# A change to a kernel

A Trainium2 kernel in raw Bass. Each change is traced through the code before it is run; then its result is given, and at the end why.

## The inputs

The reference program's inputs, by name, type and shape:

~~~text
x: float32 [2, 1024, 256]
ctx_512: float32 [2, 77, 128]
g_xattn: float32 [2]
g_ffn: float32 [2]
L0_xattn_Wq: float32 [256, 256]
L0_xattn_bq: float32 [256]
L0_xattn_Wk: float32 [128, 256]
L0_xattn_bk: float32 [256]
L0_xattn_Wv: float32 [128, 256]
L0_xattn_bv: float32 [256]
L0_ffn_w1: float32 [256, 1024]
L0_ffn_b1: float32 [1024]
L0_ffn_w2: float32 [1024, 256]
L0_ffn_b2: float32 [256]
L1_xattn_Wq: float32 [256, 256]
L1_xattn_bq: float32 [256]
L1_xattn_Wk: float32 [128, 256]
L1_xattn_bk: float32 [256]
L1_xattn_Wv: float32 [128, 256]
L1_xattn_bv: float32 [256]
L1_xattn_Wo: float32 [256, 256]
L1_xattn_bo: float32 [256]
L1_ffn_wg: float32 [256, 8]
L1_ffn_w1: float32 [8, 256, 1024]
L1_ffn_b1: float32 [8, 1024]
L1_ffn_w2: float32 [8, 1024, 256]
L1_ffn_b2: float32 [8, 256]
~~~

## The kernel

This version passes the check below. Parts that the changes do not touch are left out, as marked.

~~~python
from contextlib import ExitStack
import concourse.bass as bass
from concourse import mybir
F32 = mybir.dt.float32
F32R = mybir.dt.float32r
BF16 = mybir.dt.bfloat16
I32 = mybir.dt.int32
U32 = mybir.dt.uint32
ALU = mybir.AluOpType
ACT = mybir.ActivationFunctionType
AX_X = mybir.AxisListType.X
P = 128
GRID8 = 1.5 * 2.0 ** 15
GRID0 = 1.5 * 2.0 ** 23
STEP = 0.25
STEP_UNITS = 64
LN_EPS = 1e-5
GATE_EPS = 1e-9
ORDER = [0, 1, 2, 3, 5, 6, 7, 8, 4, 9]
ROUNDS = ([(0, c) for c in range(4)] + [(1, c) for c in range(4)]
          + [(2, 0), (2, 1), (2, 2), (3, 0), (2, 3), (3, 1), (3, 2), (3, 3), (3, 4)])
PIECES = [(0, 4), (4, 4), (8, 4), (12, 2), (14, 2)]
APPLY_AT, TURN_AT, COLUMNS_AT = {7: 0, 11: 1, 14: 2}, {8: 0, 12: 1, 15: 2, 16: 3}, {9: 0, 13: 1, 16: 2, 17: 3}
LAG, LAG_B = 3, 4
def bcast(ap, shape):
    return ap.to_broadcast(shape)
def flamingo_gated_two_layers(nc, x, ctx_512, g_xattn, g_ffn,
                              Wq0, bq0, Wk0, bk0, Wv0, bv0, w1_0, b1_0, w2_0, b2_0,
                              Wq1, bq1, Wk1, bk1, Wv1, bv1, Wo1, bo1, wg, w1, b1, w2, b2, out):
    B, S, D = x.shape
    KEYS, CD = ctx_512.shape[1:]
    FF = w1_0.shape[1]
    NE = wg.shape[1]
    TOK = B * S
    NT = TOK // P
    NC = NT // 4
    KD = D // P
    PAIRS = FF // (2 * P)
    HEADS, HD = 16, D // 16
    HH = HEADS // KD
    HK = HH * KEYS
    KJ = -(-HK // P)
    CAP = 2 * TOK // NE
    SLOT_TILES = NE * CAP // P
    KP = KEYS + 1
    NB_PAIRS = NC * PAIRS
    RING = 2 * PAIRS
    NS = 8
    assert CD == P and KD == 2 and CAP == 512 and NT == 16 and NE == 8
    xf = x.rearrange("b s d -> (b s) d").rearrange("(t p) d -> p t d", p=P)
    out_rows = out.rearrange("b s d -> (b s) d")
    out_tiles = out_rows.rearrange("(t p) d -> p t d", p=P)
    normed_rows = nc.dram_tensor("normed_rows", [TOK, D], F32).ap()
    normed_tiles = normed_rows.rearrange("(t p) d -> p t d", p=P)
    with ExitStack() as ctx:
        def sb(name, shape, dt=F32):
            return ctx.enter_context(nc.sbuf_tensor(name, shape, dt))
        def sem(name):
            return ctx.enter_context(nc.semaphore(name))
# ... lines 60 to 66 left out
        hT_hi = sb("hT_hi", [P, 4, 2, 512], F32R)
        hT_lo = sb("hT_lo", [P, 4, 2, 512], F32R)
# ... lines 69 to 79 left out
        NBR = 8 + 8 * NE + 8
# ... lines 81 to 94 left out
        slot_gate = sb("slot_gate", [P, SLOT_TILES])
        src_idx = sb("src_idx", [P, SLOT_TILES], I32)
        dst_idx = sb("dst_idx", [P, SLOT_TILES], I32)
        PS = ctx.enter_context(nc.psum_tensor("PS", [P, 8, 512], F32))
        B1_0, B1, BK0, BQ0, BQ1, BK1 = 0, 8, 8 + 8 * NE, 10 + 8 * NE, 12 + 8 * NE, 14 + 8 * NE
        def view(a, *shape):
            n = 1
            for s in shape:
                n *= s
            v = tmp[:, a:a + n]
            names = " ".join(f"d{i}" for i in range(len(shape)))
            if len(shape) == 1:
                return v
            return v.rearrange(f"p ({names}) -> p {names}", **{f"d{i}": s for i, s in enumerate(shape)})
        at = [0]
        def take(*shape):
            n = 1
            for s in shape:
                n *= s
            v = view(at[0], *shape)
            at[0] += n
            return v
# ... lines 117 to 158 left out
        def small_take(*shape):
            n = 1
            for d in shape:
                n *= d
            v = view(r_at[0], *shape)
            r_at[0] += n
            return v
# ... lines 166 to 197 left out
        b2e_bc = kv[:, 0:NE * D].rearrange("p (e d) -> p e d", e=NE)
        tg_unit = small[:, 19:20]
        pick_row = w_hi[:, 5, :, :, :].rearrange("p a b c -> p (a b c)").rearrange("p (r n) -> p r n", n=P)
        bias_hl, bias_hi = w_hi[:, 6, 0, 0, 0:P], w_hi[:, 6, 0, 1, 0:P]
        gD = view(0, 2, 2, 512)
        yD = view(2048, 2, 4, D)
        tD = view(4096, 4, D)
        T = PS[:, 0:2, :]
        H = PS[:, 2:6, :].rearrange("p (s f) n -> p s f n", s=2)
        O = PS[:, 6:8, :].rearrange("p b (t d) -> p (b t) d", d=D)
        ST = PS[0:KP, 2, :]
        SA = PS[:, 3, 0:4 * KEYS].rearrange("p (t n) -> p t n", t=4)
        ATA = PS[:, 2, :]
        SC = PS[:, 2:5, :]
        AT0, AT1, PV = PS[:, 5, :], PS[:, 6, :], PS[:, 7, 0:2 * (P + HH)]
        LG = PS[:, 1, 0:4 * NE].rearrange("p (t e) -> p t e", t=4)
        def score_set(i):
            return [pair for pair in (i, 3 + i, 6 + i) if pair < HEADS // 2]
        x_loaded = [sem(f"x_loaded{c}") for c in range(NC)]
        first_loaded = sem("first_loaded")
        setup_loaded = sem("setup_loaded")
        late_loaded = sem("late_loaded")
        raw_loaded = [sem(f"raw_loaded{s}") for s in range(2)]
        consts_made = sem("consts_made")
        pool_chain = sem("pool_chain")
# ... lines 223 to 256 left out
        hhi_ready = sem("hhi_ready")
        hlo_ready = sem("hlo_ready")
        hT_used = sem("hT_used")
        half_done = sem("half_done")
# ... lines 261 to 298 left out
        sum_ready = sem("sum_ready")
        y_ready = sem("y_ready")
        added = sem("added")
        def round_of(stage, c):
            return ROUNDS.index((stage, c))
        NR = len(ROUNDS)
        def tiles_of(r):
            if r >= NR:
                return 0, 4
            stage, c = ROUNDS[r]
            return PIECES[c] if stage == 3 else (4 * c, 4)
        def saves_before(r):
            return sum(1 for q in range(r % 2, r, 2) if ROUNDS[q][0] == 3)
        def x_ready(eng, stage, c):
            if stage == 0:
                eng.wait_ge(x_loaded[c], 16)
            elif stage == 1:
                eng.wait_ge(x1_ready, 4 * (c + 1))
            elif stage == 2:
                eng.wait_ge(x2_ready, c + 1)
            else:
                eng.wait_ge(x3_ready, PIECES[c][0] + PIECES[c][1])
        def round_used(eng, r):
            s, c = ROUNDS[r] if r < NR else (4, 0)
            if s == 0:
                eng.wait_ge(a_columns, c + 1)
            elif s == 1:
                eng.wait_ge(hid_ready, PAIRS * (c + 1))
            elif s == 2:
                eng.wait_ge(q_ready, c + 1)
            elif s == 3:
                eng.wait_ge(lgT_ready, c + 1)
            else:
                eng.wait_ge(hid_ready, NB_PAIRS + PAIRS * (r - NR + 1))
        block = ctx.enter_context(nc.Block())
        N_FIRST, N_LATER = 9, 11
        @block.sync
        def _(sp):
            def first(dst, src):
                sp.dma_start(dst, src).then_inc(first_loaded, 16)
            def later(dst, src):
                sp.dma_start(dst, src).then_inc(setup_loaded, 16)
            def load_x(c):
                sp.dma_start(xr[:, 4 * c:4 * c + 4, :], xf[:, 4 * c:4 * c + 4, :]).then_inc(x_loaded[c], 16)
            load_x(0)
            first(ctx_sb[0:KEYS, :, :], ctx_512.rearrange("b k d -> k b d"))
            first(wk0_sb, Wk0)
            first(wq0_sb, Wq0.rearrange("(k p) e -> p k e", p=P))
            first(bias_rows[B1_0:B1_0 + 8, :], b1_0.rearrange("(r p) -> r p", p=P))
            first(bias_rows[B1:B1 + 8 * NE, :], b1.rearrange("e (r p) -> (e r) p", p=P))
# ... lines 349 to 380 left out
            def save(d):
                r = round_of(3, d)
                i, n = tiles_of(r)
                sp.wait_ge(x3_ready, i + n)
                sp.dma_start(out_tiles[:, i:i + n, :], xr[:, i:i + n, :]).then_inc(out_init, 16)
                sp.wait_ge(xn_ready, r + 1)
                sp.dma_start(normed_tiles[:, i:i + n, :], xn[:, r % 2, 0:n, :]).then_inc(xn_saved[r % 2], 16)
# ... lines 388 to 403 left out
        def _(pool):
            def link(ins, n=[0]):
                n[0] += 1
                ins.then_inc(pool_chain, 1)
                pool.wait_ge(pool_chain, n[0])
# ... lines 409 to 428 left out
            def power(r):
                pool.wait_ge(var_ready, r + 1)
                n = tiles_of(r)[1]
                pool.tensor_tensor(rstd[:, r % NS, 0:n], ve[:, r % NS, 0:n], minus_half[:, 0:n],
                                   ALU.pow).then_inc(rstd_ready, 1)
            def low_parts(u):
                pool.wait_ge(w_hi_ready, u + 1)
                pool.tensor_tensor(w_lo[:, u % RING, :, :, :].rearrange("p a b c -> p (a b c)"),
                                   w_raw[:, u % 2, :, :, :].rearrange("p a b c -> p (a b c)"),
                                   w_hi[:, u % RING, :, :, :].rearrange("p a b c -> p (a b c)").bitcast(F32),
                                   ALU.subtract).then_inc(w_lo_ready, 1)
            for r in range(3):
                power(r)
            def place_keys():
                pool.wait_ge(a_max, 2)
                pool.wait_ge(setup_sbuf, 4)
                for m in range(KD):
                    for b in range(2):
                        pool.tensor_tensor(Kblk[:, m, b, :].rearrange("p (h k) -> p h k", h=HH),
                                           bcast(KT1[:, m, b, :].unsqueeze(1), [P, HH, KEYS]),
                                           bcast(headmask.unsqueeze(2), [P, HH, KEYS]), ALU.mult).then_inc(keys_placed, 1)
            for c in range(NC):
                low_parts(c)
# ... lines 452 to 455 left out
            power(2 * NC)
            pool.wait_ge(hT_used, NB_PAIRS)
            pool.wait_ge(x2_ready, NC)
            flag = dict(allow_small_or_imprecise_dtypes=True)
# ... lines 460 to 475 left out
            def gather(e):
                if e == 0:
                    pool.wait_ge(idx_ready, 1)
                    for r in (NR, NR + 1):
                        pool.wait_ge(xn_saved[r % 2], 16 * saves_before(r))
                pool.wait_ge(tr_ready, NR + e - 1)
                for j in range(4):
                    a = 4 * e + j
                    pool.indirect_dma_start(xn[:, (NR + e) % 2, j, :], None, normed_rows,
                                            bass.IndirectOffsetOnAxis(ap=src_idx[:, a:a + 1].bitcast(U32), axis=0),
                                            bounds_check=TOK - 1, oob_is_err=False).then_inc(gathered[e % 2][j], 16)
            def scatter(e):
                if e == 0:
                    pool.wait_ge(out_init, 16 * len(PIECES))
                else:
                    pool.wait_ge(added, 64 * e)
                for j in range(4):
                    a = 4 * e + j
                    pool.wait_ge(y_ready, a + 1)
                    pool.indirect_dma_start(out_rows,
                                            bass.IndirectOffsetOnAxis(ap=dst_idx[:, a:a + 1].bitcast(U32), axis=0),
                                            yD[:, e % 2, j, :], None, bounds_check=TOK - 1, oob_is_err=False,
                                            compute_op=ALU.add).then_inc(added, 16)
            gather(0)
            gather(1)
            for e in range(NE):
                if e + 2 < NE:
                    gather(e + 2)
                scatter(e)
            pool.wait_ge(added, 64 * NE)
        @block.scalar
        def _(act):
            def link(ins, n=[0]):
                n[0] += 1
                ins.then_inc(act_chain, 1)
                act.wait_ge(act_chain, n[0])
            def x_hi(r):
                act.wait_ge(tr_ready, r + 1)
                if r >= 2:
                    round_used(act, r - 2)
                n = P * tiles_of(r)[1]
                act.activation(xT_hi[:, r % 2, :, 0:n], T[:, :, 0:n], ACT.Copy).then_inc(xhi_ready, 1)
            def high_parts(u):
                act.wait_ge(raw_loaded[u % 2], 32 * (u // 2 + 1))
                if u >= RING:
                    v = u - RING
                    last = NB_PAIRS if v < PAIRS else NB_PAIRS + v - PAIRS + 1
                    act.wait_ge(hT_used, last)
                if u == RING - 1:
                    act.wait_ge(a_scores, NC)
                act.activation(w_hi[:, u % RING, :, :, :].rearrange("p a b c -> p (a b c)"),
                               w_raw[:, u % 2, :, :, :].rearrange("p a b c -> p (a b c)"),
                               ACT.Copy).then_inc(w_hi_ready, 1)
# ... lines 529 to 548 left out
            def apply(r):
                act.wait_ge(shift_ready, 1 if r < 2 * NC else 2)
                act.wait_ge(tr_ready, r - 1)
                c = ROUNDS[r][1]
                if r >= NC + 3:
                    act.wait_ge(x2_ready, r - NC - 2)
                for i in range(4):
                    ins = act.activation(xn[:, r % 2, i, :], xr[:, 4 * c + i, :], ACT.Identity,
                                         bias=shift_by[:, r % 4, i:i + 1], scale=rstd[:, r % NS, i:i + 1])
                ins.then_inc(xn_ready, 1)
            def to_grid(g):
                act.wait_ge(hid_ready, g + 1)
                if g == 0:
                    act.wait_ge(late_split, 1)
                    act.wait_ge(keys_placed, 4)
                    act.wait_ge(val_copied, KJ)
                if g >= 2:
                    act.wait_ge(weighted, g - 1)
                act.activation(aB[:, g % 2, :, :], H[:, g % 2, :, :], ACT.Identity,
                               bias=small[:, 18:19]).then_inc(grid_ready, 1)
            to_grid(0)
            apply(NC + 1)
            for g in range(NB_PAIRS + 1):
# ... lines 572 to 582 left out
                if g >= 1:
                    k = g - 1
                    act.wait_ge(quant_ready, k + 1)
                    if k >= 4:
                        act.wait_ge(hT_used, k - 3)
                    act.activation(hT_hi[:, k % 4, :, :], hB[:, k % 2, :, :].bitcast(I32), ACT.Copy,
                                   scale=2.0 ** -8).then_inc(hhi_ready, 1)
                if g < NB_PAIRS:
                    if g % PAIRS == 0:
# ... lines 592 to 594 left out
            def copy_queries(c):
                act.wait_ge(q_ready, c + 1)
                for m in range(KD):
                    act.activation(qT[:, m, :], T[:, m, :], ACT.Identity,
                                   bias=biasT[:, BQ1 + m:BQ1 + m + 1]).then_inc(q_copied, 1)
            def copy_logits(c):
                act.wait_ge(lgT_ready, c + 1)
                if c >= 1:
                    act.wait_ge(lg_ready, c)
                n = P * PIECES[c][1]
                act.activation(lgT[0:NE, 0:n], T[0:NE, 0, 0:n], ACT.Copy).then_inc(lgT_copied, 1)
            copy_queries(0)
            for t in range(NT + 2):
# ... lines 608 to 637 left out
                if t < NT:
# ... lines 639 to 642 left out
                    if t == 1:
                        act.wait_ge(hT_used, NB_PAIRS)
                    if t % 2 == 1:
                        high_parts(PAIRS + t // 2)
            copy_logits(3)
            x_hi(round_of(3, 4))
            copy_logits(4)
            act.wait_ge(rt_in, 1)
            act.activation(elog, elog, ACT.Exp).then_inc(rt_exp, 1)
            act.wait_ge(rt_consts, 6)
            act.wait_ge(rt_tile, 1)
            act.activation(sel_tok[:, :, 0, :], onehotA, ACT.Copy, scale=part1).then_inc(rt_sel, 1)
            x_hi(NR)
            act.wait_ge(rt_hot, 5)
            for G in range(NE * PAIRS):
                e, p = divmod(G, PAIRS)
                act.wait_ge(hid_ready, NB_PAIRS + G + 1)
                if G >= 2:
                    act.wait_ge(hlo_ready, NB_PAIRS + G - 1)
                for f in range(2):
                    col = B1 + 8 * e + 2 * p + f
                    act.activation(gD[:, G % 2, f, :], H[:, G % 2, f, :], ACT.Gelu,
                                   bias=biasT[:, col:col + 1]).then_inc(e_gelu, 1)
                if p == 2 and e + 1 < NE:
                    x_hi(NR + e + 1)
                u = 3 * PAIRS + G - LAG - 1
                if 3 * PAIRS <= u < (NE + 1) * PAIRS:
                    high_parts(u)
        @block.vector
        def _(dve):
            marks = [0]
            def mark(ins):
                marks[0] += 1
                ins.then_inc(dve_chain, 1)
                return marks[0]
            def link(ins):
                dve.wait_ge(dve_chain, mark(ins))
# ... lines 680 to 693 left out
            def apply(r):
                dve.wait_ge(rstd_ready, r + 1)
                if r >= 2:
                    dve.wait_ge(tr_ready, r - 1)
                if saves_before(r):
                    dve.wait_ge(xn_saved[r % 2], 16 * saves_before(r))
                first, n = tiles_of(r)
                for i in range(n):
                    ins = dve.tensor_scalar(xn[:, r % 2, i, :], xr[:, first + i, :],
                                            mv[:, r % NS, i, 0:1], rstd[:, r % NS, i:i + 1],
                                            ALU.subtract, ALU.mult)
                ins.then_inc(xn_ready, 1)
            def x_lo(r):
                dve.wait_ge(xhi_ready, r + 1)
                n = P * tiles_of(r)[1]
                dve.tensor_tensor(xT_lo[:, r % 2, :, 0:n], T[:, :, 0:n], xT_hi[:, r % 2, :, 0:n].bitcast(F32),
                                  ALU.subtract).then_inc(xlo_ready, 1)
            link(dve.memset(small[:, 16:17], -GRID8))
            link(dve.memset(small[:, 17:18], STEP - GRID8))
# ... lines 713 to 736 left out
            def rest_of_setup():
                dve.tensor_copy(ctx_rep, bcast(ctxT.unsqueeze(2), [P, 2, HH, KEYS]))
                dve.wait_ge(setup_loaded, 16 * N_LATER)
                dve.wait_ge(setup_psum, 4)
                dve.tensor_tensor(V0[0:KEYS, :, :], PS[0:KEYS, 7, :].rearrange("p (b d) -> p b d", b=2),
                                  bcast(bv0_bc[0:KEYS, :].unsqueeze(1), [KEYS, 2, D]), ALU.add)
                for m in range(KD):
                    ins = dve.tensor_scalar(KT1[:, m, :, :], PS[:, 5, m * 2 * KEYS:(m + 1) * 2 * KEYS]
                                            .rearrange("p (b k) -> p b k", b=2),
                                            biasT[:, BK1 + m:BK1 + m + 1], None, ALU.add)
                ins.then_inc(setup_sbuf, 1)
            def split_first_bias():
                dve.tensor_tensor(pick_row, bcast(ident[:, 0:8].unsqueeze(2), [P, 8, P]),
                                  bcast(ident[:, 32:40].unsqueeze(2), [P, 8, P]), ALU.add)
                dve.tensor_copy(bias_hl[0:8, :], b1_rows[0:8, :])
                link(dve.tensor_copy(bias_hi[32:40, :], b1_rows[32:40, :]))
                dve.tensor_tensor(bias_hl[32:40, :], b1_rows[32:40, :], bias_hi[32:40, :].bitcast(F32),
                                  ALU.subtract).then_inc(bias_split, 1)
            def split_queries():
                dve.tensor_copy(wq_hi[:, :, :], wq1_raw)
                link(dve.tensor_copy(wg_hi[:, :, :], wg_raw[:, :, :]))
                dve.tensor_tensor(wq_lo[:, :, :], wq1_raw, wq_hi[:, :, :].bitcast(F32), ALU.subtract)
                dve.tensor_tensor(wg_lo[:, :, :], wg_raw[:, :, :], wg_hi[:, :, :].bitcast(F32),
                                  ALU.subtract).then_inc(late_split, 1)
            def output_units():
                dve.wait_ge(late_loaded, 48)
                dve.tensor_scalar(b2_bc[:, :], b2_bc[:, :], 256.0, None, ALU.mult).then_inc(late_split, 1)
                dve.tensor_scalar(tg_unit, tg[:, 2:3], 2.0 ** -8, None, ALU.mult).then_inc(late_split, 1)
            def value_setup(j):
                n = min(P, HK - j * P)
# ... lines 767 to 777 left out
            for c in range(NC):
                dve.wait_ge(a_scores, c + 1)
                dve.tensor_reduce(nmaxA, SA, AX_X, ALU.max, negate=True).then_inc(a_max, 1)
                if c == 0:
                    rest_of_setup()
# ... lines 783 to 809 left out
            def shifts(r, n):
                dve.wait_ge(rstd_ready, r + n)
                here = slice(r % 4, r % 4 + n)
                at = slice(r % NS, r % NS + n)
                dve.scalar_tensor_tensor(out=shift_by[:, here, :], in0=mv[:, at, :, 0], scalar=-1.0,
                                         in1=rstd[:, at, :], op0=ALU.mult, op1=ALU.mult).then_inc(shift_ready, 1)
            shifts(NC + 1, 3)
            def segment(g):
                a, k = aB[:, g % 2, :, :], kB[:, g % 2, :, :]
                dve.wait_ge(grid_ready, g + 1)
                if g >= 2:
                    dve.wait_ge(quant_ready, g - 1)
                dve.tensor_scalar(k.bitcast(I32), a.bitcast(I32), -STEP_UNITS, None,
                                  ALU.bitwise_and).then_inc(knot_ready, 1)
                dve.wait_ge(knot_ready, g + 1)
                offset_at[g % 2] = mark(dve.tensor_scalar(a.bitcast(I32), a.bitcast(I32), STEP_UNITS - 1, None,
                                                          ALU.bitwise_and))
            offset_at = [0, 0]
            def interpolate(g):
                k = kB[:, g % 2, :, :]
                dve.wait_ge(gelu_ready, 2 * (g + 1))
                dve.tensor_tensor(k, k, g0B[:, g % 2, :, :], ALU.subtract).then_inc(rise_ready, 1)
                dve.wait_ge(dve_chain, offset_at[g % 2])
                dve.wait_ge(rise_ready, g + 1)
                dve.scalar_tensor_tensor(out=k, in0=k, scalar=256.0 / STEP_UNITS, in1=aB[:, g % 2, :, :].bitcast(I32),
                                         op0=ALU.mult, op1=ALU.mult).then_inc(weighted, 1)
            def quantise(g):
                dve.wait_ge(weighted, g + 1)
                if g >= 2:
                    dve.wait_ge(hlo_ready, g - 1)
                dve.scalar_tensor_tensor(out=hB[:, g % 2, :, :].bitcast(I32), in0=g0B[:, g % 2, :, :], scalar=256.0,
                                         in1=kB[:, g % 2, :, :], op0=ALU.mult, op1=ALU.add).then_inc(quant_ready, 1)
            def low_half(g):
                dve.wait_ge(hhi_ready, g + 1)
                if g >= 4:
                    dve.wait_ge(hT_used, g - 3)
                dve.scalar_tensor_tensor(out=hT_lo[:, g % 4, :, :], in0=hB[:, g % 2, :, :].bitcast(I32),
                                         scalar=2.0 ** -8, in1=hT_hi[:, g % 4, :, :].bitcast(F32),
                                         op0=ALU.mult, op1=ALU.subtract).then_inc(hlo_ready, 1)
            def ffn_output(c):
                dve.wait_ge(hT_used, PAIRS * (c + 1))
                dve.wait_ge(tr_ready, NC + c + 2)
                dve.scalar_tensor_tensor(out=xn[:, (c + 1) % 2, :, :].bitcast(I32), in0=O, scalar=256.0, in1=bcast(b2_bc[:, :].unsqueeze(1), [P, 4, D]),
                                         op0=ALU.mult, op1=ALU.add).then_inc(o_free, 1)
            def ffn_residual(c):
                dve.wait_ge(o_free, c + 1)
                dve.scalar_tensor_tensor(out=xr[:, 4 * c:4 * c + 4, :], in0=xn[:, (c + 1) % 2, :, :].bitcast(I32),
                                         scalar=tg_unit,
                                         in1=xr[:, 4 * c:4 * c + 4, :], op0=ALU.mult,
                                         op1=ALU.add).then_inc(x2_ready, 1)
# ... lines 860 to 900 left out
            def normalise(s):
                dve.wait_ge(c_pv, s + 1)
                pv = PV.rearrange("p (m n) -> p m n", m=2)
                rc = recC[:, s % 2, :].rearrange("p (m h) -> p m h", m=2)
                if s >= 2:
                    dve.wait_ge(c_ctr, s - 1)
                link(dve.reciprocal(rc, pv[:, :, P:P + HH]))
                dve.tensor_tensor(conc[:, s % 2, :].rearrange("p (m h d) -> p m h d", m=2, h=HH),
                                  pv[:, :, 0:P].rearrange("p m (h d) -> p m h d", h=HH),
                                  bcast(rc.unsqueeze(3), [P, 2, HH, HD]), ALU.mult).then_inc(c_conc, 1)
            def heads_residual(s):
                dve.wait_ge(c_wo, s + 1)
                y = yC[:, s % 2, :]
                dve.tensor_tensor(y, AT1[:, 256:512], bo_bc[:, :], ALU.add).then_inc(c_wofree, 1)
                dve.wait_ge(c_wofree, s + 1)
                dve.scalar_tensor_tensor(out=xr[:, s, :], in0=y, scalar=tg[:, 1:2], in1=xr[:, s, :],
                                         op0=ALU.mult, op1=ALU.add).then_inc(x3_ready, 1)
            def take_logits(c):
                dve.wait_ge(lg_ready, c + 1)
                first, n = PIECES[c]
                dve.tensor_copy(logits[:, first:first + n, :], LG[:, 0:n, :]).then_inc(lg_copied, 1)
            def top_two(c):
                first, n = PIECES[c]
# ... lines 924 to 969 left out
            def last_stats(r):
                first, n = tiles_of(r)
                dve.wait_ge(rstd_ready, r - NS + 1)
                for i in range(n):
                    if i == n - 1:
                        heads_residual(first + i)
                    dve.wait_ge(x3_ready, first + i + 1)
                    ins = dve.bn_stats(st[:, r % 2, i, :], xr[:, first + i, :])
                link(ins)
# ... lines 979 to 992 left out
            top_two(4).then_inc(rt_rank, 1)
            dve.tensor_tensor(elog, logits, bcast(top[:, :, 0:1], [P, NT, NE]), ALU.subtract).then_inc(rt_in, 1)
            dve.wait_ge(rt_rank, 2)
            tile_count = PS[:, 5, 256:512]
# ... lines 997 to 1011 left out
            def rows_hot(part):
                for q in range(8 * part, 8 * part + 8):
                    ins = dve.tensor_scalar(onehotB[:, q, :], iota_b, bl[:, q:q + 1], None, ALU.is_equal)
                ins.then_inc(rt_hot, 1)
            dve.tensor_tensor(onehotA, bcast(al.unsqueeze(2), [P, 32, 32]),
                              bcast(iota_a.unsqueeze(1), [P, 32, 32]), ALU.is_equal).then_inc(rt_tile, 1)
            dve.wait_ge(rt_tile, 1)
            for k in range(2):
# ... lines 1020 to 1046 left out
            link(dve.tensor_copy(gate_bf[:, 0, :, :], gval))
            link(dve.tensor_tensor(gleft, gval, gate_bf[:, 0, :, :], ALU.subtract))
            link(dve.tensor_copy(gate_bf[:, 1, :, :], gleft))
            link(dve.tensor_tensor(gleft, gleft, gate_bf[:, 1, :, :], ALU.subtract))
            link(dve.tensor_copy(gate_bf[:, 2, :, :], gleft))
            x_lo(NR)
            for a in range(3):
                ins = dve.tensor_tensor(sel_gate[:, :, a, :], onehotA,
                                        bcast(gate_bf[:, a, :, :].rearrange("p k t -> p (k t)").unsqueeze(2),
                                              [P, 32, 32]), ALU.mult)
            ins.then_inc(rt_hot, 1)
            def split_hidden(G):
                k = NB_PAIRS + G
                dve.wait_ge(e_gelu, 2 * (G + 1))
                dve.wait_ge(hT_used, k - 3)
                dve.tensor_copy(hT_hi[:, k % 4, :, :], gD[:, G % 2, :, :]).then_inc(hhi_ready, 1)
                dve.wait_ge(hhi_ready, k + 1)
                dve.tensor_tensor(hT_lo[:, k % 4, :, :], gD[:, G % 2, :, :],
                                  hT_hi[:, k % 4, :, :].bitcast(F32), ALU.subtract).then_inc(hlo_ready, 1)
            def low_parts(u):
                dve.wait_ge(w_hi_ready, u + 1)
                dve.tensor_tensor(w_lo[:, u % RING, :, :, :].rearrange("p a b c -> p (a b c)"),
                                  w_raw[:, u % 2, :, :, :].rearrange("p a b c -> p (a b c)"),
                                  w_hi[:, u % RING, :, :, :].rearrange("p a b c -> p (a b c)").bitcast(F32),
                                  ALU.subtract).then_inc(w_lo_ready, 1)
            def expert_out(e):
                if e == 0:
                    dve.wait_ge(b2e_loaded, 16)
                if e >= 1:
                    dve.wait_ge(y_ready, 4 * e)
                if e >= 2:
                    dve.wait_ge(added, 64 * (e - 1))
                def add_bias(tiles):
                    dve.tensor_tensor(tD[:, tiles, :], O[:, tiles, :],
                                      bcast(b2e_bc[:, e, :].unsqueeze(1), [P, tiles.stop - tiles.start, D]),
                                      ALU.add).then_inc(sum_ready, 1)
                def scale(tiles):
                    for j in range(tiles.start, tiles.stop):
                        dve.tensor_scalar(yD[:, e % 2, j, :], tD[:, j, :], slot_gate[:, 4 * e + j:4 * e + j + 1],
                                          None, ALU.mult).then_inc(y_ready, 1)
                if e < NE - 1:
                    dve.wait_ge(hT_used, NB_PAIRS + PAIRS * (e + 1))
                    add_bias(slice(0, 4))
                    dve.wait_ge(sum_ready, e + 1)
                    scale(slice(0, 4))
                else:
                    dve.wait_ge(half_done, NC + e + 1)
                    add_bias(slice(0, 2))
                    dve.wait_ge(sum_ready, e + 1)
                    scale(slice(0, 2))
                    dve.wait_ge(hT_used, NB_PAIRS + PAIRS * (e + 1))
                    add_bias(slice(2, 4))
                    dve.wait_ge(sum_ready, e + 2)
                    scale(slice(2, 4))
            for G in range(NE * PAIRS + LAG):
                if G < NE * PAIRS:
                    if G % PAIRS == 3 and G // PAIRS + 1 < NE:
                        x_lo(NR + G // PAIRS + 1)
                    split_hidden(G)
                    if G == 1:
                        dve.wait_ge(rt_slots, 2)
                        link(dve.tensor_copy(slot_gate[:, :], T[:, 0, 64:96]))
                        link(dve.tensor_tensor(slot_gate[:, :], slot_gate[:, :], T[:, 0, 32:64], ALU.add))
                        dve.tensor_tensor(slot_gate[:, :], slot_gate[:, :], T[:, 0, 0:32], ALU.add).then_inc(gates_read, 1)
                    u = 3 * PAIRS + G - LAG - 1
                    if 3 * PAIRS <= u < (NE + 1) * PAIRS:
                        low_parts(u)
                if G >= LAG and (G - LAG) % PAIRS == PAIRS - 1:
                    expert_out((G - LAG) // PAIRS)
        @block.tensor
        def _(pe):
            def split_mm(o, lhs, rhs, start, stop, skip=False):
                (lh, ll), (rh, rl) = lhs, rhs
                pe.matmul(o, lh, rh, start=start, stop=False, skip_group_check=skip)
                pe.matmul(o, lh, rl, start=False, stop=False, skip_group_check=skip)
                return pe.matmul(o, ll, rh, start=False, stop=stop, skip_group_check=skip)
            def transpose_x(r):
                if r < NR:
                    pe.wait_ge(xn_ready, r + 1)
                T_free()
                turned[0] += 1
                for i in range(tiles_of(r)[1]):
                    if r >= NR:
                        e = r - NR
                        pe.wait_ge(gathered[e % 2][i], 16 * (e // 2 + 1))
                    for k in range(KD):
                        ins = pe.transpose(T[:, k, P * i:P * i + P], xn[:, r % 2, i, P * k:P * k + P], ident[:, :])
                    if r == NR and i < 3:
                        keep_warm(3, 3)
                ins.then_inc(tr_ready, 1)
            def xT(r, k, a=0, n=512):
                return xT_hi[:, r % 2, k, a:a + n], xT_lo[:, r % 2, k, a:a + n]
            turned, queries, logit_chunks, logit_rows = [0], [0], [0], [0]
            def T_free():
                if turned[0]:
                    pe.wait_ge(xlo_ready, turned[0])
                if queries[0]:
                    pe.wait_ge(q_copied, KD * queries[0])
                if logit_chunks[0]:
                    pe.wait_ge(lgT_copied, logit_chunks[0])
                if logit_rows[0]:
                    pe.wait_ge(lg_copied, logit_rows[0])
            def keep_warm(bank, n):
                for _ in range(n):
                    pe.matmul(PS[:, bank, :].rearrange("p (a b) -> p a b", a=4), ones_bf[:, :],
                              bcast(ones_bf[:, :].unsqueeze(1), [P, 4, P]), start=True, stop=True)
# ... lines 1153 to 1164 left out
            def keys(bank, w):
                for m in range(KD):
                    ins = pe.matmul(PS[:, bank, m * 2 * KEYS:(m + 1) * 2 * KEYS], w[:, P * m:P * m + P],
                                    ctxT.rearrange("p b k -> p (b k)"), start=True, stop=True)
                return ins
# ... lines 1170 to 1183 left out
            def values(j):
                n = min(P, HK - j * P)
                if j >= 2:
                    pe.wait_ge(val_copied, j - 1)
                for b in range(2):
                    rows = ctx_rep[:, b, :, :].rearrange("p h k -> p (h k)")[:, P * j:P * j + n]
                    ins = pe.matmul(PS[0:n, 4 + j % 2, D * b:D * b + D], rows, wv1_sb, start=True, stop=True)
                ins.then_inc(val_psum, 1)
            keep_warm(7, 5)
            pe.wait_ge(setup_sbuf, 3)
            for c in range(NC):
# ... lines 1195 to 1223 left out
                    pe.wait_ge(x1_ready, 4 * c)
                    keep_warm(6, 4)
                pe.wait_ge(a_trcopied, c + 1)
                for i in range(4):
                    ins = pe.matmul(O[:, i, :], eAT[0:KEYS, P * i:P * i + P], V0[0:KEYS, b, :],
                                    start=True, stop=True)
                ins.then_inc(a_pv, 1)
            values(KJ - 1)
            def unit_of(g):
                return g % PAIRS if g < NB_PAIRS else g - NB_PAIRS + PAIRS
            def hidden(g):
                r = NC + g // PAIRS if g < NB_PAIRS else NR + (g - NB_PAIRS) // PAIRS
                u = unit_of(g)
                pe.wait_ge(xlo_ready, r + 1)
                pe.wait_ge(w_lo_ready, u + 1)
                if 2 <= g < NB_PAIRS:
                    pe.wait_ge(grid_ready, g - 1)
                elif g == 0:
                    pe.wait_ge(a_trcopied, NC)
                elif g == 1:
                    pe.wait_ge(val_copied, KJ)
                elif g >= NB_PAIRS + 2:
                    pe.wait_ge(e_gelu, 2 * (g - NB_PAIRS - 1))
                if g == 0:
                    pe.wait_ge(bias_split, 1)
                for f in range(2):
                    if g < NB_PAIRS:
                        pe.matmul(H[:, g % 2, f, :].rearrange("p (a b) -> p a b", a=4),
                                  bias_hl, bcast(pick_row[:, 2 * (g % PAIRS) + f, :].unsqueeze(1), [P, 4, P]),
                                  start=True, stop=False)
                    for k in range(KD):
                        w = [a[:, u % RING, 0, k, P * f:P * f + P] for a in (w_hi, w_lo)]
                        ins = split_mm(H[:, g % 2, f, :], w, xT(r, k), k == 0 and g >= NB_PAIRS, k == KD - 1)
                ins.then_inc(hid_ready, 1)
            def project(g):
                u = unit_of(g)
                n, p = divmod(g, PAIRS)
                pe.wait_ge(hlo_ready, g + 1)
                if p == 0 and 0 < n <= NC:
                    pe.wait_ge(o_free, n)
                elif p == 0 and n > NC:
                    pe.wait_ge(sum_ready, n - NC)
                for i in range(4):
                    for f in range(2):
                        h = [a[:, g % 4, f, P * i:P * i + P] for a in (hT_hi, hT_lo)]
                        w = [a[:, u % RING, 1, f, :] for a in (w_hi, w_lo)]
                        first = p == 0 and f == 0 and i % 2 == 0
                        last = p == PAIRS - 1 and f == 1 and i % 2 == 1
                        ins = split_mm(O[:, i, :], h, w, first, last, skip=True)
                    if i == 1 and p == PAIRS - 1:
                        ins.then_inc(half_done, 1)
                ins.then_inc(hT_used, 1)
            def queries_of(c):
                pe.wait_ge(xlo_ready, round_of(2, c) + 1)
                T_free()
                for m in range(KD):
                    for k in range(KD):
                        w = [a[:, k, P * m:P * m + P] for a in (wq_hi, wq_lo)]
                        ins = split_mm(T[:, m, :], w, xT(round_of(2, c), k), k == 0, k == KD - 1)
                ins.then_inc(q_ready, 1)
                queries[0] += 1
# ... lines 1285 to 1321 left out
            def logits_columns(c):
                r = round_of(3, c)
                pe.wait_ge(xlo_ready, r + 1)
                T_free()
                n = P * PIECES[c][1]
                for k in range(KD):
                    ins = split_mm(T[0:NE, 0, 0:n], (wg_hi[:, k, :], wg_lo[:, k, :]), xT(r, k, 0, n),
                                   k == 0, k == KD - 1)
                ins.then_inc(lgT_ready, 1)
                logit_chunks[0] += 1
            def logits_rows(c):
                pe.wait_ge(lgT_copied, c + 1)
                for i in range(PIECES[c][1]):
                    ins = pe.transpose(LG[:, i, :], lgT[0:NE, P * i:P * i + P], ident[0:NE, 0:NE])
                ins.then_inc(lg_ready, 1)
                logit_rows[0] += 1
            def turn_heads(s):
                pe.wait_ge(c_conc, s + 1)
                pe.wait_ge(c_copB, min(s + 2, NT))
                if s >= 1:
                    pe.wait_ge(c_wofree, s)
                for k in range(KD):
                    ins = pe.transpose(AT1[:, P * k:P * k + P], conc[:, s % 2, P * k:P * k + P], ident[:, :])
                ins.then_inc(c_ctr, 1)
            def turn(s, q, dst):
                m, j = divmod(ORDER[q], KJ)
                n = min(P, HK - j * P)
                e = eC[:, s % 2, :, :].rearrange("p h k -> p (h k)")
                return pe.transpose(dst[0:n, :], e[:, m * HK + j * P:m * HK + j * P + n], ident[:, :])
# ... lines 1351 to 1433 left out
            pe.matmul(PS[:, 5, 0:256], tri[:, :], marks, start=True, stop=True)
            pe.matmul(PS[:, 5, 256:512], ones_bf[:, :], marks, start=True, stop=True).then_inc(rt_rank, 1)
            keep_warm(3, 0)
            pe.wait_ge(rt_sel, 2)
# ... lines 1438 to 1442 left out
            def gates_of_slots():
                pe.wait_ge(rt_hot, 5)
                T_free()
                for q in range(32):
                    ins = pe.matmul(T[:, 0, 0:96], onehotB[:, q, :],
                                    sel_gate[:, q, :, :].rearrange("p a n -> p (a n)"),
                                    start=(q == 0), stop=(q == 31))
                ins.then_inc(rt_slots, 1)
            keep_warm(3, 16)
            transpose_x(NR)
            keep_warm(3, 9)
            for G in range(NE * PAIRS + LAG):
                if G < NE * PAIRS:
                    hidden(NB_PAIRS + G)
                    if G == 1:
                        gates_of_slots()
                    if G == 2:
                        pe.wait_ge(gates_read, 1)
                    if G % PAIRS == 2 and G // PAIRS + 1 < NE:
                        transpose_x(NR + G // PAIRS + 1)
                if G >= LAG:
                    project(NB_PAIRS + G - LAG)
_INS = ["x", "ctx_512", "g_xattn", "g_ffn",
        "L0_xattn_Wq", "L0_xattn_bq", "L0_xattn_Wk", "L0_xattn_bk", "L0_xattn_Wv", "L0_xattn_bv",
# ... lines 1467 to 1470 left out
def kernel(**inputs):
# ... lines 1472 to 1476 left out
    for name in _INS:
        a = np.ascontiguousarray(inputs[name])
        arrays[f"in_{name}"] = a
        args.append(nc.dram_tensor(f"in_{name}", a.shape, mybir.dt.from_np(a.dtype), kind="ExternalInput").ap())
    out = nc.dram_tensor("out", inputs["x"].shape, F32, kind="ExternalOutput").ap()
# ... lines 1482 to 1485 left out
~~~

## The check

Each version is built for the chip and then run in the instruction-level simulator with its race detector on. The run must end, and the outputs must be finite and agree with the reference within bounds. A version can fail by a data race, a semaphore race, a deadlock, NaN or inf, wrong values, a read of memory that it has not written, or a refusal by the build. The simulator fills memory that was never written with NaN and refuses most reads of bytes that still belong to an earlier tile. The race detector takes semaphore waits and drains, with what follows from them, as order. Queue order serves between TensorE's matmuls and transposes, except in the row-tile case below; on another engine it does not order a compute instruction's write after an earlier compute instruction's read, whatever the distance. It also counts as data races, when nothing orders them, two engines on one PSUM bank and 32-partition quadrant, reads included; two matmuls from different row tiles of one tiling mode into one bank and quadrant; and two Pool instructions in which different Q7 cores both read or both write the same 16 partitions, the cores being counted from each operand's start partition. A wait on an engine's compute instruction covers its earlier compute instructions. Most reads of SBUF or PSUM bytes last written under another tensor's name are refused, padding included.

## Change 1, to the kernel above

~~~diff
--- before.py
+++ after.py
@@ -45,6 +45,7 @@
     KP = KEYS + 1
     NB_PAIRS = NC * PAIRS
     RING = 2 * PAIRS
+    NG = (NE + 1) * PAIRS
     NS = 8
     assert CD == P and KD == 2 and CAP == 512 and NT == 16 and NE == 8
     xf = x.rearrange("b s d -> (b s) d").rearrange("(t p) d -> p t d", p=P)
@@ -210,6 +211,7 @@
         ATA = PS[:, 2, :]
         SC = PS[:, 2:5, :]
         AT0, AT1, PV = PS[:, 5, :], PS[:, 6, :], PS[:, 7, 0:2 * (P + HH)]
+        O_last = PS[:, 1:2, 0:D]
         LG = PS[:, 1, 0:4 * NE].rearrange("p (t e) -> p t e", t=4)
         def score_set(i):
             return [pair for pair in (i, 3 + i, 6 + i) if pair < HEADS // 2]
@@ -330,6 +332,11 @@
                 eng.wait_ge(lgT_ready, c + 1)
             else:
                 eng.wait_ge(hid_ready, NB_PAIRS + PAIRS * (r - NR + 1))
+        def step_of(G):
+            e, p = min(G // PAIRS, NE - 1), G % PAIRS
+            if G < (NE - 1) * PAIRS:
+                return e, p, 0, 4
+            return e, p, 2 * (G // PAIRS - NE + 1), 2
         block = ctx.enter_context(nc.Block())
         N_FIRST, N_LATER = 9, 11
         @block.sync
@@ -654,14 +661,14 @@
             act.activation(sel_tok[:, :, 0, :], onehotA, ACT.Copy, scale=part1).then_inc(rt_sel, 1)
             x_hi(NR)
             act.wait_ge(rt_hot, 5)
-            for G in range(NE * PAIRS):
-                e, p = divmod(G, PAIRS)
+            for G in range(NG):
+                e, p, _, n = step_of(G)
                 act.wait_ge(hid_ready, NB_PAIRS + G + 1)
                 if G >= 2:
                     act.wait_ge(hlo_ready, NB_PAIRS + G - 1)
                 for f in range(2):
                     col = B1 + 8 * e + 2 * p + f
-                    act.activation(gD[:, G % 2, f, :], H[:, G % 2, f, :], ACT.Gelu,
+                    act.activation(gD[:, G % 2, f, 0:P * n], H[:, G % 2, f, 0:P * n], ACT.Gelu,
                                    bias=biasT[:, col:col + 1]).then_inc(e_gelu, 1)
                 if p == 2 and e + 1 < NE:
                     x_hi(NR + e + 1)
@@ -1057,49 +1064,49 @@
             ins.then_inc(rt_hot, 1)
             def split_hidden(G):
                 k = NB_PAIRS + G
+                n = P * step_of(G)[3]
                 dve.wait_ge(e_gelu, 2 * (G + 1))
                 dve.wait_ge(hT_used, k - 3)
-                dve.tensor_copy(hT_hi[:, k % 4, :, :], gD[:, G % 2, :, :]).then_inc(hhi_ready, 1)
+                dve.tensor_copy(hT_hi[:, k % 4, :, 0:n], gD[:, G % 2, :, 0:n]).then_inc(hhi_ready, 1)
                 dve.wait_ge(hhi_ready, k + 1)
-                dve.tensor_tensor(hT_lo[:, k % 4, :, :], gD[:, G % 2, :, :],
-                                  hT_hi[:, k % 4, :, :].bitcast(F32), ALU.subtract).then_inc(hlo_ready, 1)
+                dve.tensor_tensor(hT_lo[:, k % 4, :, 0:n], gD[:, G % 2, :, 0:n],
+                                  hT_hi[:, k % 4, :, 0:n].bitcast(F32), ALU.subtract).then_inc(hlo_ready, 1)
             def low_parts(u):
                 dve.wait_ge(w_hi_ready, u + 1)
                 dve.tensor_tensor(w_lo[:, u % RING, :, :, :].rearrange("p a b c -> p (a b c)"),
                                   w_raw[:, u % 2, :, :, :].rearrange("p a b c -> p (a b c)"),
                                   w_hi[:, u % RING, :, :, :].rearrange("p a b c -> p (a b c)").bitcast(F32),
                                   ALU.subtract).then_inc(w_lo_ready, 1)
-            def expert_out(e):
-                if e == 0:
+            def expert_out(e, tiles, signal, count):
+                dve.wait_ge(signal, count)
+                t, w = tiles.stop - tiles.start, sums[0]
+                if w:
+                    dve.wait_ge(y_ready, y_of[w - 1])
+                o = O_last if tiles.start == 3 else O[:, tiles, :]
+                dve.tensor_tensor(tD[:, tiles, :], o, bcast(b2e_bc[:, e, :].unsqueeze(1), [P, t, D]),
+                                  ALU.add).then_inc(sum_ready, 1)
+                sums[0] += 1
+                dve.wait_ge(sum_ready, sums[0])
+                for j in range(tiles.start, tiles.stop):
+                    dve.tensor_scalar(yD[:, e % 2, j, :], tD[:, j, :], slot_gate[:, 4 * e + j:4 * e + j + 1],
+                                      None, ALU.mult).then_inc(y_ready, 1)
+                y_of.append(4 * e + tiles.stop)
+            sums, y_of = [0], []
+            def expert_done(n):
+                if n == 0:
                     dve.wait_ge(b2e_loaded, 16)
-                if e >= 1:
-                    dve.wait_ge(y_ready, 4 * e)
-                if e >= 2:
-                    dve.wait_ge(added, 64 * (e - 1))
-                def add_bias(tiles):
-                    dve.tensor_tensor(tD[:, tiles, :], O[:, tiles, :],
-                                      bcast(b2e_bc[:, e, :].unsqueeze(1), [P, tiles.stop - tiles.start, D]),
-                                      ALU.add).then_inc(sum_ready, 1)
-                def scale(tiles):
-                    for j in range(tiles.start, tiles.stop):
-                        dve.tensor_scalar(yD[:, e % 2, j, :], tD[:, j, :], slot_gate[:, 4 * e + j:4 * e + j + 1],
-                                          None, ALU.mult).then_inc(y_ready, 1)
-                if e < NE - 1:
-                    dve.wait_ge(hT_used, NB_PAIRS + PAIRS * (e + 1))
-                    add_bias(slice(0, 4))
-                    dve.wait_ge(sum_ready, e + 1)
-                    scale(slice(0, 4))
+                if 2 <= n < NE:
+                    dve.wait_ge(added, 64 * (n - 1))
+                used = NB_PAIRS + PAIRS * (n + 1)
+                if n < NE - 1:
+                    expert_out(n, slice(0, 4), hT_used, used)
+                elif n == NE - 1:
+                    expert_out(n, slice(0, 2), hT_used, used)
                 else:
-                    dve.wait_ge(half_done, NC + e + 1)
-                    add_bias(slice(0, 2))
-                    dve.wait_ge(sum_ready, e + 1)
-                    scale(slice(0, 2))
-                    dve.wait_ge(hT_used, NB_PAIRS + PAIRS * (e + 1))
-                    add_bias(slice(2, 4))
-                    dve.wait_ge(sum_ready, e + 2)
-                    scale(slice(2, 4))
-            for G in range(NE * PAIRS + LAG):
-                if G < NE * PAIRS:
+                    expert_out(NE - 1, slice(2, 3), half_done, 1)
+                    expert_out(NE - 1, slice(3, 4), hT_used, used)
+            for G in range(NG + LAG):
+                if G < NG:
                     if G % PAIRS == 3 and G // PAIRS + 1 < NE:
                         x_lo(NR + G // PAIRS + 1)
                     split_hidden(G)
@@ -1112,7 +1119,7 @@
                     if 3 * PAIRS <= u < (NE + 1) * PAIRS:
                         low_parts(u)
                 if G >= LAG and (G - LAG) % PAIRS == PAIRS - 1:
-                    expert_out((G - LAG) // PAIRS)
+                    expert_done((G - LAG) // PAIRS)
         @block.tensor
         def _(pe):
             def split_mm(o, lhs, rhs, start, stop, skip=False):
@@ -1230,9 +1237,13 @@
                 ins.then_inc(a_pv, 1)
             values(KJ - 1)
             def unit_of(g):
-                return g % PAIRS if g < NB_PAIRS else g - NB_PAIRS + PAIRS
+                if g < NB_PAIRS:
+                    return g % PAIRS
+                e, p, _, _ = step_of(g - NB_PAIRS)
+                return (e + 1) * PAIRS + p
             def hidden(g):
-                r = NC + g // PAIRS if g < NB_PAIRS else NR + (g - NB_PAIRS) // PAIRS
+                e, _, first, n = step_of(g - NB_PAIRS) if g >= NB_PAIRS else (0, 0, 0, 4)
+                r = NC + g // PAIRS if g < NB_PAIRS else NR + e
                 u = unit_of(g)
                 pe.wait_ge(xlo_ready, r + 1)
                 pe.wait_ge(w_lo_ready, u + 1)
@@ -1253,7 +1264,8 @@
                                   start=True, stop=False)
                     for k in range(KD):
                         w = [a[:, u % RING, 0, k, P * f:P * f + P] for a in (w_hi, w_lo)]
-                        ins = split_mm(H[:, g % 2, f, :], w, xT(r, k), k == 0 and g >= NB_PAIRS, k == KD - 1)
+                        ins = split_mm(H[:, g % 2, f, 0:P * n], w, xT(r, k, P * first, P * n), k == 0 and g >= NB_PAIRS,
+                                       k == KD - 1)
                 ins.then_inc(hid_ready, 1)
             def project(g):
                 u = unit_of(g)
@@ -1261,16 +1273,19 @@
                 pe.wait_ge(hlo_ready, g + 1)
                 if p == 0 and 0 < n <= NC:
                     pe.wait_ge(o_free, n)
-                elif p == 0 and n > NC:
+                elif p == 0 and NC < n < NC + NE:
                     pe.wait_ge(sum_ready, n - NC)
-                for i in range(4):
+                _, _, tile, count = step_of(g - NB_PAIRS) if g >= NB_PAIRS else (0, 0, 0, 4)
+                for i in range(tile, tile + count):
                     for f in range(2):
-                        h = [a[:, g % 4, f, P * i:P * i + P] for a in (hT_hi, hT_lo)]
+                        a = P * (i - tile)
+                        h = [t[:, g % 4, f, a:a + P] for t in (hT_hi, hT_lo)]
                         w = [a[:, u % RING, 1, f, :] for a in (w_hi, w_lo)]
-                        first = p == 0 and f == 0 and i % 2 == 0
-                        last = p == PAIRS - 1 and f == 1 and i % 2 == 1
-                        ins = split_mm(O[:, i, :], h, w, first, last, skip=True)
-                    if i == 1 and p == PAIRS - 1:
+                        alone = count == 2 and i >= 2
+                        first = p == 0 and f == 0 and (i % 2 == 0 or alone)
+                        last = p == PAIRS - 1 and f == 1 and (i % 2 == 1 or alone)
+                        ins = split_mm(O_last[:, 0, :] if alone and i == 3 else O[:, i, :], h, w, first, last, skip=True)
+                    if i == 2 and g == NB_PAIRS + NG - 1:
                         ins.then_inc(half_done, 1)
                 ins.then_inc(hT_used, 1)
             def queries_of(c):
@@ -1451,8 +1466,8 @@
             keep_warm(3, 16)
             transpose_x(NR)
             keep_warm(3, 9)
-            for G in range(NE * PAIRS + LAG):
-                if G < NE * PAIRS:
+            for G in range(NG + LAG):
+                if G < NG:
                     hidden(NB_PAIRS + G)
                     if G == 1:
                         gates_of_slots()
~~~

### Trace

1. Hunks in order.
- `NG = (NE + 1) * PAIRS`: a new count.
- `O_last = PS[:, 1:2, 0:D]`: a new view of PSUM bank 1, the second bank of `T`.
- `step_of(G)`: maps a step to expert, pair, first tile and tile count.
- Scalar loop: runs to `NG`; `gD`, `H` cut to `0:P*n`; `e_gelu`.
- Vector `split_hidden`: `hT_hi`, `hT_lo`, `gD` cut to `0:n`.
- `expert_out`/`expert_done`: new `sum_ready`, `y_ready`, `half_done`, `hT_used` counts; touches `tD`, `yD`, `O`, `O_last`.
- Vector loop: runs to `NG + LAG`.
- Tensor `unit_of`, `hidden`, `project`: weight units, H columns, O tiles, start/stop flags, `sum_ready` wait, `half_done` increment.
- Tensor loop bound.

2. Constants. Bias rows are 8 per expert at 128 each, and `col = B1 + 8 * e + 2 * p + f` uses 2 per pair, so PAIRS=4, NC=4, NB_PAIRS=16, RING=8, NG=36. `step_of(0)` = (0,0,0,4); `step_of(27)` = (6,3,0,4); `step_of(28)` = (7,0,0,2); `step_of(31)` = (7,3,0,2); `step_of(32)`: e=min(8,7)=7, p=0, first 2*(8-7)=2, n=2; `step_of(35)` = (7,3,2,2). Expert 7 is run in two halves, all four tiles covered.

3. Weights: do the ring slots survive the second pass? `unit_of` gives 32..35 for G=28..31 and again for 32..35. `high_parts(u)` has u=G+8 with `3 * PAIRS <= u < (NE + 1) * PAIRS`, so G=4..27 and u up to 35; at G=28 u=36 is skipped, on ScalarE and VectorE alike. Nothing overwrites slots 0..3 after unit 35. The waits in `high_parts` reach hT_used 16+27-4+1=40, a part of the numbering that did not move. Closed.

4. Input columns: `xT(r, k, P * first, P * n)` gives 0:512 ordinarily, 0:256 for G=28..31, 256:512 for 32..35, with r=NR+7 throughout. Is that xT slot rewritten? `x_hi` needs `e + 1 < NE`, false at e=7; `x_lo` and `transpose_x` need `G // PAIRS + 1 < NE`, false at 7 and 8. No.

5. H and gD. `hidden` writes `H[:, g % 2, f, 0:P * n]` with start on k==0 for experts, which clears only that bank. ScalarE reads the same columns after `hid_ready` 16+G+1. For G=35 the tensor engine waits `e_gelu` 2*34=68, which is the Gelu of G=33 in the same H slot. gD slot G%2 waits hlo_ready 16+G-1, that is split G-2. At G=35 that is 50, reached by split 33. Closed.

6. hT ring. `split_hidden(35)`: k=51, waits hT_used 48, i.e. project step 47, which filled slot 51%4=3. `project` reads `a = P * (i - tile)`, so columns 0..255 of the halves, exactly the bytes written. The comprehension variable `a` in `w` does not leak in Python 3, and `h` is built before it. Closed.

7. O, first half. At G=28, n=g//4=11, NC=4, so `NC < n < NC + NE` holds and `sum_ready` 7 is awaited. Sums before that: experts 0..6, one each, 7 in all. So expert 6's read of banks 6 and 7 is finished. Tiles 0 and 1 go to bank 6: start at i=0, f=0; tile 1 finds clear bits and overwrites. The Trainium skill on PSUM allows this: only the first matmul of the bank carries first_mm and columns are disjoint.

8. O, second half with no wait. At G=32, n=12, and the condition is false. Is anything still reading the destinations? Tile 2 lies in bank 7, untouched since expert 6, whose read was awaited at G=28. Tile 3 goes to `O_last`, bank 1. Bank 1's last writer is `transpose_x(NR+7)` at G=26; its readers are `x_hi(NR+7)` and then `x_lo(NR+7)`, which waits on xhi_ready. `hidden` at G=28 waits `xlo_ready, r + 1`, so both reads precede project 32, issued at trip 35. `gates_of_slots` uses bank 0 at G=1. The line `pe.wait_ge(xlo_ready, r + 1)` closes it.

9. Flags for the second half. `alone` is true for i=2 and i=3, so both start at p=0, f=0 and stop at p=3, f=1. They sit in different banks, so neither start clears the other's bits. Twelve split passes each accumulate correctly, and tile 3 never touches bank 7.

10. PSUM bank conflicts. `expert_done(7)` reads `O[:, 0:2]`, bank 6, after hT_used 48 (project G=31), while later projects write banks 7 and 1 and hidden writes 2..5: disjoint. `expert_done(8)` first reads tile 2 in bank 7 after `half_done` 1. That increment sits on tile 2's last matmul at `i == 2 and g == NB_PAIRS + NG - 1`, g=51; matmuls complete in program order, and what follows goes to bank 1 only. Then `O_last` is read after hT_used 16+36=52, the very last project. No conflict.

11. Is `half_done` short of increments anywhere? It now counts once. The printed waiter is the count-1 wait; `ffn_output` uses hT_used. Left-out lines show nothing to rest on.

12. Vector counts. `sums` runs 0..9. y_of = 4,8,...,28,30,31,32. For n=7, w=7: waits y_ready 28; then 30; then 31. y_ready has 4 per expert through 28, then +2, +1, +1, matching. sum_ready self-waits 1..10 match. All those increments are VectorE's own. tD slices are therefore free when rewritten, and the sum is complete before scaling. Shapes: `tD[:, 3:4, :]`, `O_last` and bias are all [128,1,256]; only one PSUM tensor input. Legal.

13. Removed waits. `y_ready 4*e` becomes the y_of wait; `added 64*(e-1)` stays for n=2..7, guarding `yD[:, e % 2]`; n=8 is the same expert, covered by n=7's wait. `b2e_loaded` stays at n=0. Scatter 7 waits y_ready 29..32, each tile's count still in order.

14. Deadlock. Vector trip G=34 blocks on hT_used 48, posted by tensor trip 34 after hidden(34), which needs e_gelu 66 (Gelu 32); that Gelu needs hlo_ready 47 (split 30), long issued. At trip 38, project 35 needs hlo_ready 52 from split 35 at vector trip 35. No wait refers to later work. The `added` 384 wait needs scatter 5, whose inputs precede it. Loops end at 39 trips on both engines; expert_done indices run 0..8.

15. Forecast. No fault was found. The riskiest new access is the tensor engine's write of `O_last` into bank 1 without its own wait; `pe.wait_ge(xlo_ready, r + 1)` in `hidden` orders it. Values, counts and banks agree, so the check should pass.

Verdict before the run: it passes the check (chance of passing: 92 in 100).

### Result

The version passed the check.

## Why change 1 passed

A near version failed with a data race:

~~~text
PsumBankConflict: PSUM bank conflict (core 0): DVE READ(PS) and the earlier PE WRITE(PS) both use PSUM bank 7, partitions 0-31, and nothing orders them: the earlier instruction is PE instruction #2969 and engine DVE is only synchronized with PE instructions through #2963.
Prior Instruction I-6550 :  PE Matmult out=[dt.float32@PS_set+3840:[[4096, 128], [1, 256]]] in=[dt.float32r@w_hi_set+3840:[[8192, 128], [1, 256]], dt.float32r@hT_lo_set+3712:[[4096, 128], [1, 128]]] start_tensor_calc=False stop_tensor_calc=True tile_size=(128, 128) tile_position=(0, 0)  update:S[hT_used]++1
[cut]
~~~

From that version to this one:

~~~diff
--- before.py
+++ after.py
@@ -212,4 +212,5 @@
         SC = PS[:, 2:5, :]
         AT0, AT1, PV = PS[:, 5, :], PS[:, 6, :], PS[:, 7, 0:2 * (P + HH)]
+        O_last = PS[:, 1:2, 0:D]
         LG = PS[:, 1, 0:4 * NE].rearrange("p (t e) -> p t e", t=4)
         def score_set(i):
@@ -1082,5 +1083,6 @@
                 if w:
                     dve.wait_ge(y_ready, y_of[w - 1])
-                dve.tensor_tensor(tD[:, tiles, :], O[:, tiles, :], bcast(b2e_bc[:, e, :].unsqueeze(1), [P, t, D]),
+                o = O_last if tiles.start == 3 else O[:, tiles, :]
+                dve.tensor_tensor(tD[:, tiles, :], o, bcast(b2e_bc[:, e, :].unsqueeze(1), [P, t, D]),
                                   ALU.add).then_inc(sum_ready, 1)
                 sums[0] += 1
@@ -1280,7 +1282,8 @@
                         h = [t[:, g % 4, f, a:a + P] for t in (hT_hi, hT_lo)]
                         w = [a[:, u % RING, 1, f, :] for a in (w_hi, w_lo)]
-                        first = p == 0 and f == 0 and i % 2 == 0
-                        last = p == PAIRS - 1 and f == 1 and i % 2 == 1
-                        ins = split_mm(O[:, i, :], h, w, first, last, skip=True)
+                        alone = count == 2 and i >= 2
+                        first = p == 0 and f == 0 and (i % 2 == 0 or alone)
+                        last = p == PAIRS - 1 and f == 1 and (i % 2 == 1 or alone)
+                        ins = split_mm(O_last[:, 0, :] if alone and i == 3 else O[:, i, :], h, w, first, last, skip=True)
                     if i == 2 and g == NB_PAIRS + NG - 1:
                         ins.then_inc(half_done, 1)
~~~

The place most likely to break is the split of the last expert's tiles 2 and 3. `expert_out(NE - 1, slice(2, 3), half_done, 1)` reads tile 2 in bank 7 as soon as `half_done` reaches 1. That increment sits on tile 2's last matmul, under `if i == 2 and g == NB_PAIRS + NG - 1`, and the tensor engine then goes on with tile 3.

In the near version tile 3 stayed in `O[:, 3, :]`. The message shows it: the PE write is at `PS_set+3840`, which is 7*512 + 256, the second half of bank 7; it is the matmul that updates `hT_used`, and DVE is synchronized through #2963 while the write is #2969, six matmuls later: tile 3's two `split_mm` calls.

Here `O_last = PS[:, 1:2, 0:D]` sends tile 3 to bank 1, and `alone` gives it its own start and stop, so the read of bank 7 meets no later write. Bank 1 is free by then: `pe.wait_ge(xlo_ready, r + 1)` in `hidden` covers the last reads of `T`. Tile 3 is read only after `hT_used` reaches 52.

The rule, from the check and the PSUM page: two engines on one bank and quadrant need an order, disjoint columns or not.

On a chip. No chip run of this version is shown, and a pass in the simulator leaves that open.

The trace in hindsight. Step 10 decided it: bank 7 is read after `half_done` while "what follows goes to bank 1 only". Step 8 closed the new bank's earlier readers.

Step 9 is false in "Twelve split passes each": for one tile there are 4 pairs times 2 values of f, so 8 `split_mm` calls, 24 matmuls. The finding does not depend on it. Step 6 is also wrong in saying that project step 47 "filled" slot 3: `split_hidden` fills the slot and `project` only reads it; the wait on `hT_used` 48 is right all the same.

The rest recounts: NG 36, `sum_ready` 7 before G=28, `y_of` 28, 30, 31, 32, `hT_used` 52. Step 11 rested partly on left-out lines for other waiters on `half_done`; the pass settles that doubt in the simulator.

To carry over. When a reader is released partway through a group of PSUM writes, check which bank the writer's remaining matmuls use, and who last read any bank they are moved to.
